# A change to a kernel

A Trainium2 kernel in raw Bass. Each change is traced through the code before it is run; then its result is given, and at the end why.

## The inputs

From the reference program:

~~~python
kernel_name = 'mk_conv_preact_d2_conv_nchw1024_r2_9e8e17'
~~~

The reference program's inputs, by name, type and shape:

~~~text
x: float32 [16, 512, 32, 32]
L0_conv_W: float32 [8, 64, 576]
L0_conv_b: float32 [8, 64]
L1_conv_conv1_w: float32 [128, 512]
L1_conv_conv1_b: float32 [128]
L1_conv_bn1_g: float32 [128]
L1_conv_bn1_b: float32 [128]
L1_conv_bn1_m: float32 [128]
L1_conv_bn1_v: float32 [128]
L1_conv_off_w: float32 [18, 128, 3, 3]
L1_conv_off_b: float32 [18]
L1_conv_dconv_w: float32 [128, 128, 3, 3]
L1_conv_dconv_b: float32 [128]
L1_conv_bn2_g: float32 [128]
L1_conv_bn2_b: float32 [128]
L1_conv_bn2_m: float32 [128]
L1_conv_bn2_v: float32 [128]
L1_conv_conv2_w: float32 [512, 128]
L1_conv_conv2_b: float32 [512]
L1_conv_bn3_g: float32 [512]
L1_conv_bn3_b: float32 [512]
L1_conv_bn3_m: float32 [512]
L1_conv_bn3_v: float32 [512]
~~~

## The kernel

This version passes the check below. Parts that the changes do not touch are left out, as marked.

~~~python
# ... lines 1 to 7 stand in the diff
    ACT = mybir.ActivationFunctionType
    IMAGES, CHANNELS, HEIGHT, WIDTH = 16, 512, 32, 32
    PIX = HEIGHT * WIDTH
    HALF = PIX // 2
    HROWS = HEIGHT // 2
    QUADS = CHANNELS // 128
    GROUPS = 8
    GIN = CHANNELS // GROUPS
    TAPS = 9
# ... lines 17 to 20 left out
    HPLANE = PITCH * (HEIGHT + 3)
    NDX = ROWS + PITCH
    CH = 128
    OFFS = 2 * TAPS
    CHUNKS = 2 * TAPS
    SLOTS = CHUNKS
    SHIFT = 7
    RING = 3
    TBUFS = 3
# ... lines 30 to 36 stand in the diff
        def sb(name, shape, dt):
# ... lines 38 to 44 stand in the diff
        norm1 = sb("norm1", [128, PIX], f32)
        diff = sb("diff", [128, NDX + 2 * ROWS], f32)
        h_sb = sb("h_sb", [128, HPLANE], f32)
        h_split = sb("h_split", [128, 2, HPLANE], f16)
        table_sb = sb("table_sb", [128, TBUFS, ROW], f32)
# ... lines 50 to 78 stand in the diff
        posf = sb("posf", [128, 8 * OFFS], f32)
        posg = sb("posg", [128, 8 * OFFS], f32)
# ... lines 81 to 87 stand in the diff
        pair_ps = banks[0:2]
# ... lines 89 to 95 stand in the diff
        def_ps = banks[6]
        out_ps = banks[7]
        weights_in = sem("weights_in")
        consts_in = sem("consts_in")
        pool_passed = sem("pool_passed")
        dve_passed = sem("dve_passed")
        pe_passed = sem("pe_passed")
        zeroed = sem("zeroed")
        w_high = sem("w_high")
        w_rounded = sem("w_rounded")
# ... lines 106 to 112 stand in the diff
        chain1 = sem("chain1")
        var1_done = sem("var1_done")
        root1_done = sem("root1_done")
        scale1_done = sem("scale1_done")
        norm1_done = sem("norm1_done")
        low1_done = sem("low1_done")
        stats2_done = sem("stats2_done")
        agg2_chain = sem("agg2_chain")
# ... lines 121 to 123 left out
        recip2 = sem("recip2")
# ... lines 125 to 127 left out
        w1_done = sem("w1_done")
# ... lines 129 to 131 left out
        conv_out = sem("conv_out")
        shuf_done = sem("shuf_done")
        mid_done = sem("mid_done")
        in_done = sem("in_done")
        h_done = sem("h_done")
        h_high = sem("h_high")
        h_low = sem("h_low")
# ... lines 139 to 147 left out
        gathered = [[sem(f"gathered{n}_{i}") for i in range(PER)] for n in range(RING)]
        lerp_y = sem("lerp_y")
        val_done = sem("val_done")
        valT_done = sem("valT_done")
        val_out = sem("val_out")
        def_done = sem("def_done")
        d_out = sem("d_out")
# ... lines 155 to 162 stand in the diff
            return max(total, 0) if isinstance(image, int) else total
        def landed(image, c):
# ... lines 165 to 184 stand in the diff
        SHIFT_SLOT = 15
        H_SLOT = 16
# ... lines 187 to 196 left out
        def plane(ap, row, col, nrows):
            v = ap[:, row * PITCH:(row + nrows) * PITCH]
            return v.rearrange("p (r c) -> p r c", c=PITCH)[:, :, col:col + WIDTH]
        def chunk_at(s, lag, t, tail, b):
            v = s - SHIFT - lag
# ... lines 202 to 218 stand in the diff
                                 (w2[:, :], w_out)):
# ... lines 220 to 246 stand in the diff
                if not b:
                    return
                pool.wait_ge(pos_done, count(1, t, 1))
                for n in range(TBUFS):
                    pool.wait_ge(tile_stored[n], count(16 * TILES // TBUFS, t, 16 * TILES // TBUFS))
                for c in range(CHUNKS):
                    half, k = divmod(c, TAPS)
# ... lines 254 to 262 stand in the diff
                                ap=ridx[:, u % 2, half * PER + i, k:k + 1].bitcast(u32), axis=0),
                        ).then_inc(gathered[c % RING][i], 16)
            pool.wait_ge(weights_in, 3 * 16)
            for g in range(POOL_GROUPS, GROUPS):
                nc.gpsimd.tensor_copy(wg[:, g, :, 0:GIN], raw_wg[:, g * TAPS * GIN:(g + 1) * TAPS * GIN]
                                      .rearrange("p (k o) -> p k o", o=GIN)).then_inc(w_high, 1)
            run(pool, step)
        @block.scalar
        def _(act):
            for dst, src in ((raw_wg[0:64, :], w_group), (raw_wg[64:128, :], w_group), (raw_wo, w_off)):
                act.dma_start(dst, src).then_inc(weights_in, 16)
            def batch_norms():
                act.wait_ge(consts_in, 16 * N_CONSTS)
                act.wait_ge(zeroed, 2)
                nc.scalar.activation(bn_tmp[:, :], bn_sb[:, :, 3], ACT.Sqrt, bias=eps_sb[:, 0:1]).then_inc(bn_sqrt, 1)
                act.wait_ge(bn_chain, 4)
            def value_out(image, c):
                act.wait_ge(valT_done, count(CHUNKS, image, c + 1))
                act.wait_ge(def_done, count(CHUNKS, image, c - 1))
# ... lines 282 to 338 stand in the diff
                    act.wait_ge(h_low, count(1, nxt, 0))
                    act.wait_ge(diff_done, count(3, nxt, 0))
                    for half in (0, 1):
                        act.wait_ge(in_done, count(2, nxt, half + 1))
                        nc.scalar.activation(
                            plane(h_sb[:, :], 1 + half * HROWS, 1, HROWS),
                            pair_ps[half][:, :].rearrange("p (r c) -> p r c", c=WIDTH), ACT.Relu,
                            bias=h_bias[:, 0:1], scale=bn_s[:, 0:1]).then_inc(h_done, 1)
                    act.wait_ge(h_done, count(2, nxt, 2))
                    act.wait_ge(off_done, count(1, nxt, 0))
                    nc.scalar.activation(h_split[:, 0, :], h_sb[:, :], ACT.Copy).then_inc(h_high, 1)
                def tile_to_sbuf(m):
                    act.wait_ge(tile_done, count(TILES, t, m + 1))
                    act.wait_ge(tile_stored[m % TBUFS], count(16 * TILES // TBUFS, t, 16 * (m // TBUFS)))
                    nc.scalar.activation(table_sb[:, m % TBUFS, :], shuf_ps[m % 2][:, :], ACT.Copy).then_inc(tile_out, 1)
                def offsets_out():
                    act.wait_ge(off_done, count(1, t, 1))
                    act.wait_ge(in_done, count(2, t, 2))
# ... lines 357 to 362 stand in the diff
                        conv_to_sbuf(new if s > NEXT_CONV else nxt, CONV_THEN[s - 1])
                    if a2 and s == H_SLOT:
                        h_out()
                    image, _, c = chunk_at(s, 3, t, tail, b)
                    if image is not None and c % TAPS == TAPS - 1:
# ... lines 368 to 372 left out
                    if a1 and s == ROOT1:
                        act.wait_ge(var1_done, count(1, new, 1))
# ... lines 375 to 382 left out
                    image, _, c = chunk_at(s, 1, t, tail, b)
                    if image is not None:
                        value_out(image, c)
                    for q in W1.get(s, ()) if a2 else ():
# ... lines 387 to 394 stand in the diff
                        apply1(APPLY[s])
                        high1(APPLY[s], 0)
                    if a1 and s in SUMS:
# ... lines 398 to 404 left out
        def _(dve):
# ... lines 406 to 409 left out
            nc.vector.memset(eps_sb[:, :], EPS).then_inc(zeroed, 1)
# ... lines 411 to 423 left out
            nc.vector.tensor_tensor(wo[:, :, OFFS:2 * OFFS], raw_wo.rearrange("p (k o) -> p k o", o=OFFS),
                                    wo[:, :, 0:OFFS], ALU.subtract).then_inc(w_low, 1)
            dve.wait_ge(bn_sqrt, 1)
            nc.vector.reciprocal(bn_t[:, :], bn_tmp[:, :]).then_inc(bn_chain, 1)
            dve.wait_ge(bn_chain, 1)
            nc.vector.tensor_tensor(bn_s[:, :], bn_t[:, :], bn_sb[:, :, 0], ALU.mult)
            nc.vector.tensor_tensor(bn_tmp[:, :], bn_sb[:, :, 4], bn_sb[:, :, 2], ALU.subtract).then_inc(bn_chain, 1)
            dve.wait_ge(bn_chain, 2)
            nc.vector.tensor_tensor(bn_t[:, :], bn_tmp[:, :], bn_s[:, :], ALU.mult).then_inc(bn_chain, 1)
            dve.wait_ge(bn_chain, 3)
            nc.vector.tensor_tensor(bn_t[:, :], bn_t[:, :], bn_sb[:, :, 1], ALU.add).then_inc(bn_chain, 1)
            def step(t, u, tail, b, a2, a1):
                nxt, new = t + 1, t + 2
                def interpolate(image, parity, c):
                    half, k = divmod(c, TAPS)
                    first = (c % RING) * PER
# ... lines 440 to 446 left out
                    dve.wait_ge(valT_done, count(CHUNKS, image, c - 1))
                    dve.wait_ge(lerp_y, count(CHUNKS, image, c + 1))
                    for i in range(PER):
                        r = rows[:, first + i, :]
                        op = nc.vector.scalar_tensor_tensor(
# ... lines 452 to 461 stand in the diff
                    nc.vector.tensor_scalar(gs1[:, 0:2, :].rearrange("p a b -> p (a b)"), stat1_ps, 1.0 / PIX, None,
                                            ALU.mult).then_inc(read1_done, 1)
                    dve.wait_ge(read1_done, count(1, new, 1))
                    nc.vector.tensor_tensor(gs1[:, 5, :], gs1[:, 0, :], gs1[:, 0, :], ALU.mult).then_inc(chain1, 1)
                    dve.wait_ge(chain1, count(2, new, 1))
                    nc.vector.tensor_tensor(gs1[:, 1, :], gs1[:, 1, :], gs1[:, 5, :], ALU.subtract)\
                      .then_inc(var1_done, 1)
                def scale1():
                    dve.wait_ge(root1_done, count(1, new, 1))
                    nc.vector.reciprocal(gs1[:, 3, :], gs1[:, 2, :]).then_inc(chain1, 1)
                    dve.wait_ge(chain1, count(2, new, 2))
                    nc.vector.scalar_tensor_tensor(gs1[:, 4, :], gs1[:, 0, :], -1.0, gs1[:, 3, :], ALU.mult,
                                                   ALU.mult).then_inc(scale1_done, 1)
                def low1(q):
                    for e in (0, 1):
                        p, o = slice(64 * e, 64 * e + 64), slice(64 - 64 * e, 128 - 64 * e)
                        dve.wait_ge(norm1_done, count(3 * QUADS, new, 3 * q + e + 2))
                        nc.vector.tensor_tensor(
# ... lines 480 to 528 stand in the diff
                    nc.vector.tensor_tensor(dy, h_sb[:, PITCH:PITCH + ROWS], h_sb[:, 0:ROWS], ALU.subtract)\
                      .then_inc(diff_done, 1)
# ... lines 531 to 536 stand in the diff
                    dve.wait_ge(pos_chain, count(8, t, 1))
# ... lines 538 to 546 left out
                    nc.vector.tensor_tensor(posf[:, :], posf[:, :], posg[:, :], ALU.subtract).then_inc(pos_chain, 1)
# ... lines 548 to 553 left out
                    nc.vector.scalar_tensor_tensor(row, yx[:, :, :, 0], float(PITCH), yx[:, :, :, 1], ALU.mult,
                                                   ALU.add).then_inc(pos_chain, 1)
                    dve.wait_ge(pos_chain, count(8, t, 8))
                    nc.vector.tensor_scalar(ridx[:, u % 2, :, :], row, float(PITCH + 1), None, ALU.add)
                    nc.vector.tensor_tensor(frac[:, u % 2, :, :, :].rearrange("p a b c -> p (a b c)"), pos[:, :],
                                            posf[:, :], ALU.subtract).then_inc(pos_done, 1)
                for s in range(SLOTS):
# ... lines 561 to 571 left out
                    image, back, c = chunk_at(s, 0, t, tail, b)
                    if image is not None:
                        interpolate(image, (u - back) % 2, c)
                    if a2 and s in STATS:
                        statistics2(STATS[s])
                    if a2 and s in VAR2:
# ... lines 578 to 585 stand in the diff
                        coordinates()
                    if a2 and s == H_SLOT + 1:
                        differences()
            run(dve, step)
        @block.tensor
        def _(pe):
            pe.wait_ge(consts_in, 16 * N_CONSTS)
            def transpose_values(image, c):
                pe.wait_ge(val_done, count(CHUNKS, image, c + 1))
                pe.wait_ge(val_out, count(CHUNKS, image, c))
# ... lines 596 to 598 left out
                op.then_inc(valT_done, 1)
            def deform(image, c):
                half, k = divmod(c, TAPS)
                pe.wait_ge(val_out, count(CHUNKS, image, c + 1))
                if k == 0:
# ... lines 604 to 615 stand in the diff
                    pe.wait_ge(w_low, 1)
                    pe.wait_ge(low1_done, count(2 * QUADS, image, 2 * q + 2))
                    pe.wait_ge(conv_out, count(2 * QUADS, image, 2 * q + half - 1))
                    if q == 1:
                        pe.wait_ge(h_done, count(2, image - 1, half + 1))
                for k in range(TAPS):
                    ky, kx = divmod(k, 3)
                    for e in (0, 1):
                        op = nc.tensor.matmul(pair_ps[half][64 * e:64 * e + 64, :],
                                              wg[:, 2 * q + e, k, part * GIN:(part + 1) * GIN],
                                              plane(split1[:, 2 * q + e, :], ky + half * HROWS, kx, HROWS),
# ... lines 627 to 646 stand in the diff
                if quarter == third == 0:
                    pe.wait_ge(bias_done, count(1, image, 1))
                    pe.wait_ge(h_high, count(1, image, 1))
                if quarter == 2 and third == 0:
                    pe.wait_ge(h_low, count(1, image, 1))
# ... lines 652 to 659 left out
            def step(t, u, tail, b, a2, a1):
                nxt, new = t + 1, t + 2
                def mean1():
                    pe.wait_ge(sums_done, count(2 * QUADS, new, 2 * QUADS))
                    pe.wait_ge(pos_done, count(1, t, 1))
# ... lines 665 to 698 stand in the diff
                        pe.wait_ge(mid_done, count(2 * QUADS, nxt, m + 1) if a2 else count(2 * QUADS, t, 2 * QUADS))
# ... lines 700 to 719 left out
                for s in range(SLOTS):
# ... lines 721 to 725 left out
                    if conv_of is not None and s in CONV_FIRST:
                        group_conv(conv_of, CONV_FIRST[s])
# ... lines 728 to 733 stand in the diff
                        shift_product()
                    if s < SLOTS - 1:
                        offsets_and_table(s, 1)
                    for q in IN_CONV.get(s, ()) if a2 else ():
# ... lines 738 to 747 left out
                        transpose_offsets()
# ... lines 749 to 762 stand in the diff
            for n in range(18):
                offset_fold[64 * half + 18 * part + n, 18 * half + n] = 1
    grid = np.zeros((128, 8, 9, 2), np.float32)
    for p in range(128):
        for i in range(8):
# ... lines 768 to 774 stand in the diff
           L1_conv_bn3_b, L1_conv_bn3_m, L1_conv_bn3_v):
    import numpy as np
    import concourse.bacc as bacc
# ... lines 778 to 798 stand in the diff
    args = [nc.dram_tensor(name, a.shape, mybir.dt.from_np(a.dtype), kind="ExternalInput").ap()
            for name, a in arrays.items()]
    tables = [nc.dram_tensor(f"table{n}", (9 * 128, 512), mybir.dt.float32, kind="Internal").ap() for n in (0, 1)]
    out = nc.dram_tensor("out", (16, 4, 128, 1024), mybir.dt.float32, kind="ExternalOutput").ap()
# ... lines 803 to 805 left out
~~~

## The check

Each version is built for the chip and then run in the instruction-level simulator with its race detector on. The run must end, and the outputs must be finite and agree with the reference within bounds. A version can fail by a data race, a semaphore race, a deadlock, NaN or inf, wrong values, a read of memory that it has not written, or a refusal by the build. The simulator fills memory that was never written with NaN and refuses most reads of bytes that still belong to an earlier tile. The race detector takes semaphore waits and drains, with what follows from them, as order. Queue order serves between TensorE's matmuls and transposes, except in the row-tile case below; on another engine it does not order a compute instruction's write after an earlier compute instruction's read, whatever the distance. It also counts as data races, when nothing orders them, two engines on one PSUM bank and 32-partition quadrant, reads included; two matmuls from different row tiles of one tiling mode into one bank and quadrant; and two Pool instructions in which different Q7 cores both read or both write the same 16 partitions, the cores being counted from each operand's start partition. A wait on an engine's compute instruction covers its earlier compute instructions. Most reads of SBUF or PSUM bytes last written under another tensor's name are refused, padding included.

## Change 1, to the kernel above

~~~diff
--- before.py
+++ after.py
@@ -1,7 +1,7 @@
 import concourse.bass as bass
 from concourse import mybir
 from contextlib import ExitStack
-def build_program(nc, x, w_group, b_group, w_in, w_off, b_off, w_def, w_out, bn, eye, blocks, offset_fold,
+def build_program(nc, x, w_group, b_group, w_in, w_off, b_off, w_def, w_out, bn, eye, blocks, halves, offset_fold,
                   grid, tables, out):
     f32, f16, i32, u32 = mybir.dt.float32, mybir.dt.float16, mybir.dt.int32, mybir.dt.uint32
     ALU = mybir.AluOpType
@@ -30,7 +30,8 @@
     PER = 4
     ROW = 4 * CH
     COLS = PIX // GIN
-    XBUFS = 4
+    XBUFS = 3
+    CYCLE = 6
     EPS = 1e-5
     ctx = ExitStack()
     with ctx:
@@ -38,7 +39,8 @@
             return ctx.enter_context(nc.sbuf_tensor("sb_" + name, shape, dt))
         def sem(name):
             return ctx.enter_context(nc.semaphore(name))
-        xs = sb("xs", [128, XBUFS, QUADS, PIX], f32)
+        xc = sb("xc", [128, QUADS, PIX], f32)
+        xl = sb("xl", [128, XBUFS, GROUPS, HALF], f32)
         split1 = sb("split1", [128, GROUPS, PLANE], f16)
         wg = sb("wg", [128, GROUPS, TAPS, 2 * GIN], f16)
         conv_sb = sb("conv_sb", [128, 2, PIX], f32)
@@ -50,29 +52,30 @@
         rows = sb("rows", [128, RING * PER, ROW], f32)
         val = sb("val", [128, 2, PER * CH], f32)
         valT = sb("valT", [128, 2, HALF], f32)
-        w1 = sb("w1", [128, QUADS * CH], f32)
-        w1_norm = sb("w1_norm", [128, QUADS * CH], f32)
+        w1 = sb("w1", [128, GROUPS * CH], f32)
+        w1_norm = sb("w1_norm", [128, GROUPS * CH], f32)
         wo = sb("wo", [128, TAPS, 64], f16)
         wd = sb("wd", [128, TAPS * CH], f32)
         w2 = sb("w2", [128, QUADS * 128], f32)
-        mid = sb("mid", [128, HALF], f32)
+        mid = sb("mid", [128, 2, HALF], f32)
         res = sb("res", [128, QUADS, HALF], f32)
         eye_sb = sb("eye_sb", [128, 128], f32)
         blocks_sb = sb("blocks_sb", [128, 128], f32)
+        halves_sb = sb("halves_sb", [128, 128], f32)
         ofold_sb = sb("ofold_sb", [128, 2 * OFFS], f32)
         grid_sb = sb("grid_sb", [128, 8 * OFFS], f32)
         bias0 = sb("bias0", [128, QUADS], f32)
         bias_off = sb("bias_off", [128, 1], f32)
         eps_sb = sb("eps_sb", [128, 1], f32)
-        bn_sb = sb("bn_sb", [128, 6, 5], f32)
-        bn_s = sb("bn_s", [128, 6], f32)
-        bn_t = sb("bn_t", [128, 6], f32)
-        bn_tmp = sb("bn_tmp", [128, 6], f32)
+        bn_sb = sb("bn_sb", [128, 2 + GROUPS, 5], f32)
+        bn_s = sb("bn_s", [128, 2 + GROUPS], f32)
+        bn_t = sb("bn_t", [128, 2 + GROUPS], f32)
+        bn_tmp = sb("bn_tmp", [128, 2 + GROUPS], f32)
         raw2 = sb("raw2", [128, 2, 6], f32)
         sums1 = sb("sums1", [128, 2, QUADS], f32)
-        mv2 = sb("mv2", [128, QUADS, 2], f32)
+        mv2 = sb("mv2", [128, GROUPS, 2], f32)
         gs1 = sb("gs1", [128, 6, QUADS], f32)
-        gs2 = sb("gs2", [128, 6, QUADS], f32)
+        gs2 = sb("gs2", [128, 6, GROUPS], f32)
         h_bias = sb("h_bias", [128, 1], f32)
         pos = sb("pos", [128, 8 * OFFS], f32)
         posi = sb("posi", [128, 8 * OFFS], i32)
@@ -81,7 +84,7 @@
         frac = sb("frac", [128, 2, 8, TAPS, 2], f32)
         ridx = sb("ridx", [128, 2, 8, TAPS], i32)
         dx, dy, dxy = diff[:, 0:NDX], diff[:, NDX:NDX + ROWS], diff[:, NDX + ROWS:NDX + 2 * ROWS]
-        offs_sb = w1_norm
+        offs_sb = w1_norm[:, 0:HALF]
         raw_wg = rows[:, :, :].rearrange("p a b -> p (a b)")[:, 0:GROUPS * TAPS * GIN]
         raw_wo = diff[:, 0:TAPS * OFFS]
         banks = [ctx.enter_context(nc.psum_tensor(f"bank{n}", [128, 512], f32)) for n in range(8)]
@@ -89,7 +92,7 @@
         shuf_ps = (banks[2], banks[5])
         small_ps = banks[3]
         stat1_ps = small_ps[:, 0:2 * QUADS]
-        stat2_ps = small_ps[:, 2 * QUADS:4 * QUADS]
+        stat2_ps = small_ps[:, 2 * QUADS:2 * QUADS + 2 * GROUPS]
         shift_ps = small_ps[:, 32:33]
         offT_ps = small_ps[:, 64:64 + 8 * OFFS]
         valT_ps = banks[4]
@@ -106,7 +109,8 @@
         w_low = sem("w_low")
         bn_chain = sem("bn_chain")
         bn_sqrt = sem("bn_sqrt")
-        x_loaded = [[sem(f"x_loaded{p}{q}") for q in range(QUADS)] for p in (0, 1)]
+        xc_loaded = [sem(f"xc_loaded{q}") for q in range(QUADS)]
+        xl_loaded = [sem(f"xl_loaded{q}") for q in range(QUADS)]
         sums_done = sem("sums_done")
         mean1_done = sem("mean1_done")
         read1_done = sem("read1_done")
@@ -155,8 +159,8 @@
         out_done = sem("out_done")
         relu_done = sem("relu_done")
         sum_done = sem("sum_done")
-        stored = [sem(f"stored{n}") for n in range(QUADS)]
-        N_CONSTS = 11
+        stored = [sem(f"stored{n}") for n in (0, 1)]
+        N_CONSTS = 12
         POOL_GROUPS = 5
         def count(per, image, n):
             total = image * per + n
@@ -165,20 +169,25 @@
             return count(16 * CHUNKS // RING, image, 16 * (c // RING + 1))
         def run(eng, step):
             for t in (-2, -1, 0, 1):
-                step(t, t % XBUFS, t >= 1, t >= 0, t >= -1, True)
-            with eng.Fori(0, (IMAGES - 4) // XBUFS) as j:
-                for k in range(2, 2 + XBUFS):
-                    step(XBUFS * j + k, k % XBUFS, True, True, True, True)
-            step(IMAGES - 2, (IMAGES - 2) % XBUFS, True, True, True, False)
-            step(IMAGES - 1, (IMAGES - 1) % XBUFS, True, True, False, False)
-            step(IMAGES, IMAGES % XBUFS, True, False, False, False)
+                step(t, t % CYCLE, t >= 1, t >= 0, t >= -1, True)
+            with eng.Fori(0, (IMAGES - 4) // CYCLE) as j:
+                for k in range(2, 2 + CYCLE):
+                    step(CYCLE * j + k, k % CYCLE, True, True, True, True)
+            step(IMAGES - 2, (IMAGES - 2) % CYCLE, True, True, True, False)
+            step(IMAGES - 1, (IMAGES - 1) % CYCLE, True, True, False, False)
+            step(IMAGES, IMAGES % CYCLE, True, False, False, False)
         CONV_FIRST = {3: 7, 4: 8, 5: 9, 6: 10, 7: 11, 8: 13, 9: 14, 12: 1, 13: 3}
         CONV_THEN = {2: 6, 7: 12, 9: 15, 11: 0, 12: 2, 16: 4, 17: 5}
         NEXT_CONV = 11
         SHUFFLE = {5: (1, 0), 6: (1, 1), 8: (2, 0), 9: (2, 1), 10: (3, 0), 11: (3, 1), 15: (0, 0), 16: (0, 1)}
         NEXT_SHUFFLE = 12
         STATS = {2: 0, 7: 1, 10: 2, 12: 3}
-        PARTS2 = (slice(0, 3), slice(3, 4))
+        PARTS2 = (slice(0, 6), slice(6, 8))
+        OUT_END = {9: 0, 10: 2, 11: 4, 12: 6}
+        OUT_MID = {10: 1, 11: 3, 12: 5, 13: 7}
+        RELU_FIRST = {10: 0, 11: 2, 12: 4, 13: 6}
+        RELU_THEN = {10: 1, 11: 3, 12: 5, 13: 7}
+        RESIDUAL = {11: 0, 12: 1, 13: 2, 14: 3}
         MEAN2, VAR2, ROOT2, SCALE2 = (11, 13), (11, 13), (11, 13), (12, 14)
         W1 = {13: (0, 1, 2), 14: (3,)}
         IN_CONV = {14: (0, 1), 15: (2, 3)}
@@ -202,17 +211,12 @@
             if v >= 0:
                 return (t, 0, v) if b else (None, 0, 0)
             return (t - 1, 1, v + CHUNKS) if tail and v + CHUNKS >= 0 else (None, 0, 0)
-        def outputs_at(s, lag, t, tail, b):
-            for q in range(QUADS):
-                image, back, c = chunk_at(s, lag + q, t, tail, b)
-                if image is not None and c % TAPS == TAPS - 1:
-                    yield image, back, c // TAPS, q
         block = ctx.enter_context(nc.Block())
         @block.sync
         def _(sp):
             def load_constants():
                 sp.wait_ge(zeroed, 1)
-                for dst, src in ((blocks_sb[:, :], blocks), (bias0[:, :], b_group), (bn_sb[:, :, :], bn),
+                for dst, src in ((blocks_sb[:, :], blocks), (halves_sb[:, :], halves), (bias0[:, :], b_group), (bn_sb[:, :, :], bn),
                                  (w1[:, :], w_in), (bias_off[0:OFFS, :], b_off),
                                  (bias_off[64:64 + OFFS, :], b_off), (eye_sb[:, :], eye),
                                  (ofold_sb[:, :], offset_fold), (grid_sb[:, :], grid), (wd[:, :], w_def),
@@ -220,27 +224,41 @@
                     sp.dma_start(dst, src).then_inc(consts_in, 16)
             def step(t, u, tail, b, a2, a1):
                 new = t + 2
+                def load_shuffled(q):
+                    for half in (0, 1):
+                        src = x[bass.ds(new, 1), q, :, half * HALF:(half + 1) * HALF]
+                        sp.dma_start(xl[64 * half:64 * half + 64, (u + 2) % XBUFS, 2 * q:2 * q + 2, :],
+                                     src.rearrange("a (e c) n -> (a c) e n", e=2)).then_inc(xl_loaded[q], 16)
                 if a1:
-                    sp.wait_ge(sum_done, count(2 * QUADS, t - 2, 2 * QUADS))
-                    sp.wait_ge(sums_done, count(2 * QUADS, t, 2 * QUADS))
                     for q in range(QUADS):
-                        sp.dma_start(xs[:, (u + 2) % XBUFS, q, :], x[bass.ds(new, 1), q].rearrange("a p n -> (a p) n"))\
-                          .then_inc(x_loaded[u % 2][q], 16)
+                        sp.wait_ge(norm1_done, count(3 * QUADS, new, 3 * (q + 1 - QUADS)))
+                        sp.dma_start(xc[:, q, :], x[bass.ds(new, 1), q].rearrange("a p n -> (a p) n"))\
+                          .then_inc(xc_loaded[q], 16)
                 if not a2:
                     if a1:
                         load_constants()
+                if a1 and not tail:
+                    for q in range(QUADS):
+                        load_shuffled(q)
                 for s in range(SLOTS):
                     for m in [tile_at(s, place) for place in TABLE.get(s, ())] if b else ():
                         sp.wait_ge(tile_out, count(TILES, t, m + 1))
                         sp.dma_start(tables[u % 2][m * 128:(m + 1) * 128, :], table_sb[:, m % TBUFS, :])\
                           .then_inc(tile_stored[m % TBUFS], 16)
-                    for image, _, half, q in outputs_at(s, 5, t, tail, b):
-                        sp.wait_ge(sum_done, count(2 * QUADS, image, half * QUADS + q + 1))
-                        dst = out[bass.ds(image, 1), q].rearrange("a p n -> (a p) n")
-                        sp.dma_start(dst[:, half * HALF:(half + 1) * HALF], res[:, q, :]).then_inc(stored[q], 16)
+                    if tail and s in RESIDUAL:
+                        pair = RESIDUAL[s]
+                        sp.wait_ge(sum_done, count(GROUPS, t - 1, 2 * pair + 2))
+                        for half in (0, 1):
+                            dst = out[bass.ds(t - 1, 1), pair, :, half * HALF:(half + 1) * HALF]
+                            first = 2 * pair % QUADS
+                            sp.dma_start(dst.rearrange("a (e c) n -> (a c) e n", e=2),
+                                         res[64 * half:64 * half + 64, first:first + 2, :])\
+                              .then_inc(stored[pair % 2], 16)
+                        if a1:
+                            load_shuffled(pair)
             run(sp, step)
-            for q in range(QUADS):
-                sp.wait_ge(stored[q], 16 * IMAGES * 2)
+            for n in (0, 1):
+                sp.wait_ge(stored[n], 64 * IMAGES)
         @block.gpsimd
         def _(pool):
             def step(t, u, tail, b, a2, a1):
@@ -254,9 +272,6 @@
                     pool.wait_ge(val_done, count(CHUNKS, t, c - RING + 1))
                     pool.sem_inc(pool_passed, 1)
                     for i in range(PER):
-                        if i == 2:
-                            pool.wait_ge(valT_done, count(CHUNKS, t, c - 2))
-                            pool.sem_inc(pool_passed, 1)
                         pool.indirect_dma_start(
                             out=rows[:, (c % RING) * PER + i, :], out_offset=None, in_=tables[u % 2],
                             in_offset=bass.IndirectOffsetOnAxis(
@@ -282,57 +297,60 @@
                 nc.scalar.activation(valT[:, c % 2, :], valT_ps[:, :], ACT.Copy).then_inc(val_out, 1)
             def deform_out(image, half):
                 act.wait_ge(def_done, count(CHUNKS, image, TAPS * (half + 1)))
-                act.wait_ge(out_done, count(2 * QUADS, image, half * QUADS))
-                nc.scalar.activation(mid[:, :], def_ps[:, :], ACT.Identity, bias=bn_t[:, 1:2],
+                act.wait_ge(out_done, count(GROUPS, image, 0))
+                nc.scalar.activation(mid[:, half, :], def_ps[:, :], ACT.Identity, bias=bn_t[:, 1:2],
                                      scale=bn_s[:, 1:2]).then_inc(d_out, 1)
-            def relu_out(image, half, q):
-                act.wait_ge(out_done, count(2 * QUADS, image, half * QUADS + q + 1))
-                act.wait_ge(stored[q], count(32, image, 16 * half))
-                nc.scalar.activation(res[:, q, :], out_ps[:, :], ACT.Relu, bias=bn_t[:, 2 + q:3 + q],
-                                     scale=bn_s[:, 2 + q:3 + q]).then_inc(relu_done, 1)
+            def relu_out(image, g):
+                act.wait_ge(out_done, count(GROUPS, image, g + 1))
+                if g % 2 == 0:
+                    act.wait_ge(stored[g // 2 % 2], count(64, image, 32 * (g // 4)))
+                nc.scalar.activation(res[:, g % QUADS, :], out_ps[:, :], ACT.Relu, bias=bn_t[:, 2 + g:3 + g],
+                                     scale=bn_s[:, 2 + g:3 + g]).then_inc(relu_done, 1)
             def conv_to_sbuf(image, n):
                 q, half, part = n // 4, n // 2 % 2, n % 2
                 if part == 0:
                     return
                 act.wait_ge(conv_done, count(2 * QUADS, image, 2 * q + half + 1))
                 act.wait_ge(shuf_done, count(2 * QUADS, image, 2 * q - 2))
-                nc.scalar.activation(conv_sb[:, q % 2, half * HALF:(half + 1) * HALF], pair_ps[half][:, :],
+                by_place = conv_sb[:, q % 2, :].rearrange("p (j h c) -> p c h j", h=2, j=COLS // 2)
+                nc.scalar.activation(by_place[:, half * (GIN // 2):(half + 1) * (GIN // 2)],
+                                     pair_ps[half][:, :].rearrange("p (c h j) -> p c h j", h=2, j=COLS // 2),
                                      ACT.Identity, bias=bias0[:, q:q + 1]).then_inc(conv_out, 1)
             def step(t, u, tail, b, a2, a1):
                 nxt, new = t + 1, t + 2
-                un = (u + 2) % XBUFS
                 def sum1(q, n):
-                    act.wait_ge(x_loaded[u % 2][q], (new - u % 2) * 8 + 16)
+                    act.wait_ge(xc_loaded[q], count(16, new, 16))
                     if q == n == 0:
                         act.wait_ge(low1_done, count(2 * QUADS, new, 0))
                         act.wait_ge(mean1_done, count(1, new, 0))
                     act.wait_ge(sums_done, count(2 * QUADS, new, 2 * q + n))
-                    nc.scalar.activation(norm1[:, :], xs[:, un, q, :], (ACT.Identity, ACT.Square)[n],
+                    nc.scalar.activation(norm1[:, :], xc[:, q, :], (ACT.Identity, ACT.Square)[n],
                                          accum_out=sums1[:, n, q:q + 1]).then_inc(sums_done, 1)
                 def apply1(q):
                     act.wait_ge(scale1_done, count(1, new, 1))
                     act.wait_ge(low1_done, count(2 * QUADS, new, 2 * q))
-                    nc.scalar.activation(norm1[:, :], xs[:, un, q, :], ACT.Identity, bias=gs1[:, 4, q:q + 1],
+                    nc.scalar.activation(norm1[:, :], xc[:, q, :], ACT.Identity, bias=gs1[:, 4, q:q + 1],
                                          scale=gs1[:, 3, q:q + 1]).then_inc(norm1_done, 1)
                 def high1(q, e):
                     act.wait_ge(conv_done, count(2 * QUADS, nxt, 2 * q + 2))
                     p = slice(64 * e, 64 * e + 64)
                     nc.scalar.activation(
                         plane(split1[p, 2 * q + e, :], 1, 1, HEIGHT),
-                        xs[p, un, q, :].rearrange("p (r c) -> p r c", c=WIDTH), ACT.Identity,
+                        xc[p, q, :].rearrange("p (r c) -> p r c", c=WIDTH), ACT.Identity,
                         bias=gs1[p, 4, q:q + 1], scale=gs1[p, 3, q:q + 1]).then_inc(norm1_done, 1)
                 def root2(part):
-                    quads = PARTS2[part]
+                    groups = PARTS2[part]
                     act.wait_ge(var2_done, count(2, nxt, part + 1))
-                    nc.scalar.activation(gs2[:, 2, quads], gs2[:, 1, quads], ACT.Sqrt, bias=eps_sb[:, 0:1])\
+                    nc.scalar.activation(gs2[:, 2, groups], gs2[:, 1, groups], ACT.Sqrt, bias=eps_sb[:, 0:1])\
                       .then_inc(root2_done, 1)
                 def scale_w1(q):
                     act.wait_ge(scale2_done, count(2, nxt, 1 + q // 3))
                     act.wait_ge(in_done, count(2, nxt, 0))
                     act.wait_ge(offT_done, count(1, t, 1))
-                    w = slice(q * CH, (q + 1) * CH)
-                    nc.scalar.activation(w1_norm[:, w], w1[:, w], ACT.Identity, scale=gs2[:, 3, q:q + 1])\
-                      .then_inc(w1_done, 1)
+                    for g in (2 * q, 2 * q + 1):
+                        w = slice(g * CH, (g + 1) * CH)
+                        op = nc.scalar.activation(w1_norm[:, w], w1[:, w], ACT.Identity, scale=gs2[:, 3, g:g + 1])
+                    op.then_inc(w1_done, 1)
                 def h_out():
                     act.wait_ge(bias_done, count(1, nxt, 1))
                     act.wait_ge(tile_done, count(TILES, nxt, 0))
@@ -357,6 +375,8 @@
                     nc.scalar.activation(offs_sb[:, :], small_ps[:, :], ACT.Identity, bias=bias_off[:, 0:1])\
                       .then_inc(off_out, 1)
                 for s in range(SLOTS):
+                    if tail and s in RELU_FIRST:
+                        relu_out(t - 1, RELU_FIRST[s])
                     if s == 0 and a2:
                         conv_to_sbuf(nxt, CONV_THEN[SLOTS - 1])
                     if s - 1 in CONV_THEN and (a1 if s > NEXT_CONV else a2):
@@ -387,8 +407,8 @@
                         scale_w1(q)
                     if a2 and s in ROOT2:
                         root2(ROOT2.index(s))
-                    for image, _, half, q in outputs_at(s, 4, t, tail, b):
-                        relu_out(image, half, q)
+                    if tail and s in RELU_THEN:
+                        relu_out(t - 1, RELU_THEN[s])
                     if b and tile_at(s, 1) is not None:
                         tile_to_sbuf(tile_at(s, 1))
                     if a1 and s in APPLY:
@@ -452,10 +472,9 @@
                             val[:, c % 2, i * CH:(i + 1) * CH], r[:, CH:2 * CH],
                             frac[:, parity, half * PER + i, k, 1:2], r[:, 0:CH], ALU.mult, ALU.add)
                     op.then_inc(val_done, 1)
-                def add_residual(image, buf, half, q):
-                    dve.wait_ge(relu_done, count(2 * QUADS, image, half * QUADS + q + 1))
-                    nc.vector.tensor_tensor(res[:, q, :], res[:, q, :],
-                                            xs[:, buf, q, half * HALF:(half + 1) * HALF], ALU.add)\
+                def add_residual(image, buf, g):
+                    dve.wait_ge(relu_done, count(GROUPS, image, g + 1))
+                    nc.vector.tensor_tensor(res[:, g % QUADS, :], res[:, g % QUADS, :], xl[:, buf, g, :], ALU.add)\
                       .then_inc(sum_done, 1)
                 def variance1():
                     dve.wait_ge(mean1_done, count(1, new, 1))
@@ -480,49 +499,54 @@
                             plane(split1[o, 2 * q + e, :], 1, 1, HEIGHT),
                             norm1[p, :].rearrange("p (r c) -> p r c", c=WIDTH),
                             plane(split1[p, 2 * q + e, :], 1, 1, HEIGHT), ALU.subtract).then_inc(low1_done, 1)
-                def add_shuffled(image, buf, q, half):
-                    dve.wait_ge(shuf_done, count(2 * QUADS, image, 2 * q + half + 1))
-                    h = slice(half * HALF, (half + 1) * HALF)
-                    nc.vector.tensor_tensor(xs[:, buf, q, h], shuf_ps[half][:, :], xs[:, buf, q, h], ALU.add)\
+                def add_shuffled(image, buf, q, part):
+                    if part == 0:
+                        dve.wait_ge(xl_loaded[q], count(32, image, 32))
+                    dve.wait_ge(shuf_done, count(2 * QUADS, image, 2 * q + part + 1))
+                    dst = xl[:, buf, 2 * q:2 * q + 2, part * (HALF // 2):(part + 1) * (HALF // 2)]
+                    nc.vector.tensor_tensor(dst, shuf_ps[part].rearrange("p (e n) -> p e n", e=2), dst, ALU.add)\
                       .then_inc(mid_done, 1)
                 def statistics2(q):
                     dve.wait_ge(mid_done, count(2 * QUADS, nxt, 2 * q + 2))
-                    for a in (0, 1):
-                        op = nc.vector.bn_stats(raw2[:, a, :], xs[:, (u + 1) % XBUFS, q, a * HALF:(a + 1) * HALF])
+                    for e in (0, 1):
+                        op = nc.vector.bn_stats(raw2[:, e, :], xl[:, (u + 1) % XBUFS, 2 * q + e, :])
                     op.then_inc(agg2_chain, 1)
                     dve.wait_ge(agg2_chain, count(2 * QUADS, nxt, 2 * q + 1))
                     dve.wait_ge(mean2_done, count(2, nxt, 0))
                     dve.sem_inc(dve_passed, 1)
-                    nc.vector.bn_aggr(mv2[:, q, :], raw2[:, :, :]).then_inc(agg2_chain, 1)
+                    for e in (0, 1):
+                        op = nc.vector.bn_aggr(mv2[:, 2 * q + e, :], raw2[:, e:e + 1, :])
+                    op.then_inc(agg2_chain, 1)
                     dve.wait_ge(agg2_chain, count(2 * QUADS, nxt, 2 * q + 2))
-                    nc.vector.scalar_tensor_tensor(mv2[:, q, 1:2], mv2[:, q, 0:1], mv2[:, q, 0:1], mv2[:, q, 1:2],
-                                                   ALU.mult, ALU.add).then_inc(stats2_done, 1)
+                    for g in (2 * q, 2 * q + 1):
+                        op = nc.vector.scalar_tensor_tensor(mv2[:, g, 1:2], mv2[:, g, 0:1], mv2[:, g, 0:1],
+                                                            mv2[:, g, 1:2], ALU.mult, ALU.add)
+                    op.then_inc(stats2_done, 1)
                 def variance2(part):
-                    quads = PARTS2[part]
+                    groups = PARTS2[part]
                     dve.wait_ge(mean2_done, count(2, nxt, part + 1))
-                    nc.vector.tensor_copy(gs2[:, 0:2, quads], stat2_ps.rearrange("p (q m) -> p m q", m=2)[:, :, quads])\
+                    nc.vector.tensor_copy(gs2[:, 0:2, groups],
+                                          stat2_ps.rearrange("p (q m) -> p m q", m=2)[:, :, groups])\
                       .then_inc(read2_done, 1)
                     dve.wait_ge(read2_done, count(2, nxt, part + 1))
-                    nc.vector.tensor_tensor(gs2[:, 5, quads], gs2[:, 0, quads], gs2[:, 0, quads], ALU.mult)\
+                    nc.vector.tensor_tensor(gs2[:, 5, groups], gs2[:, 0, groups], gs2[:, 0, groups], ALU.mult)\
                       .then_inc(square2, 1)
                     dve.wait_ge(square2, count(2, nxt, part + 1))
-                    nc.vector.tensor_tensor(gs2[:, 1, quads], gs2[:, 1, quads], gs2[:, 5, quads], ALU.subtract)\
+                    nc.vector.tensor_tensor(gs2[:, 1, groups], gs2[:, 1, groups], gs2[:, 5, groups], ALU.subtract)\
                       .then_inc(var2_done, 1)
                 def scale2(part):
-                    quads = PARTS2[part]
+                    groups = PARTS2[part]
                     dve.wait_ge(root2_done, count(2, nxt, part + 1))
-                    nc.vector.reciprocal(gs2[:, 3, quads], gs2[:, 2, quads]).then_inc(recip2, 1)
+                    nc.vector.reciprocal(gs2[:, 3, groups], gs2[:, 2, groups]).then_inc(recip2, 1)
                     dve.wait_ge(recip2, count(2, nxt, part + 1))
-                    nc.vector.scalar_tensor_tensor(gs2[:, 4, quads], gs2[:, 0, quads], -1.0, gs2[:, 3, quads],
+                    nc.vector.scalar_tensor_tensor(gs2[:, 4, groups], gs2[:, 0, groups], -1.0, gs2[:, 3, groups],
                                                    ALU.mult, ALU.mult).then_inc(scale2_done, 1)
                 def bias_of_h():
                     dve.wait_ge(shift_done, count(1, nxt, 1))
                     nc.vector.tensor_scalar(h_bias[:, :], shift_ps, bn_s[:, 0:1], bn_t[:, 0:1], ALU.mult, ALU.add)\
                       .then_inc(bias_done, 1)
                 def differences():
-                    dve.wait_ge(h_high, count(1, nxt, 1))
-                    nc.vector.tensor_tensor(h_split[:, 1, :], h_sb[:, :], h_split[:, 0, :], ALU.subtract)\
-                      .then_inc(h_low, 1)
+                    dve.wait_ge(h_done, count(2, nxt, 2))
                     dve.wait_ge(tile_done, count(TILES, nxt, 0))
                     nc.vector.tensor_tensor(dx, h_sb[:, 1:NDX + 1], h_sb[:, 0:NDX], ALU.subtract)\
                       .then_inc(diff_done, 1)
@@ -531,6 +555,9 @@
                     dve.wait_ge(diff_done, count(3, nxt, 1))
                     nc.vector.tensor_tensor(dxy, dx[:, PITCH:PITCH + ROWS], dx[:, 0:ROWS], ALU.subtract)\
                       .then_inc(diff_done, 1)
+                    dve.wait_ge(h_high, count(1, nxt, 1))
+                    nc.vector.tensor_tensor(h_split[:, 1, :], h_sb[:, :], h_split[:, 0, :], ALU.subtract)\
+                      .then_inc(h_low, 1)
                 def coordinates():
                     dve.wait_ge(offT_done, count(1, t, 1))
                     nc.vector.tensor_tensor(pos[:, :], offT_ps[:, :], grid_sb[:, :], ALU.add).then_inc(pos_chain, 1)
@@ -578,8 +605,9 @@
                         variance2(VAR2.index(s))
                     if a2 and s in SCALE2:
                         scale2(SCALE2.index(s))
-                    for image, back, half, q in outputs_at(s, 5, t, tail, b):
-                        add_residual(image, (u - back) % XBUFS, half, q)
+                    if tail and s in RESIDUAL:
+                        for g in (2 * RESIDUAL[s], 2 * RESIDUAL[s] + 1):
+                            add_residual(t - 1, (u - 1) % XBUFS, g)
                     if a1 and s - 1 in APPLY:
                         low1(APPLY[s - 1])
                     if b and s == COORDINATES:
@@ -604,12 +632,14 @@
                     pe.wait_ge(d_out, count(2, image, half))
                 nc.tensor.matmul(def_ps[:, :], wd[:, k * CH:(k + 1) * CH], valT[:, c % 2, :], start=k == 0,
                                  stop=k == TAPS - 1).then_inc(def_done, 1)
-            def out_conv(image, half, q):
-                if q == 0:
-                    pe.wait_ge(d_out, count(2, image, half + 1))
-                pe.wait_ge(relu_done, count(2 * QUADS, image, half * QUADS + q))
-                nc.tensor.matmul(out_ps[:, :], w2[:, q * 128:(q + 1) * 128], mid[:, :], start=True, stop=True)\
-                  .then_inc(out_done, 1)
+            def out_conv(image, g):
+                if g == 0:
+                    pe.wait_ge(d_out, count(2, image, 2))
+                pe.wait_ge(relu_done, count(GROUPS, image, g))
+                for half in (0, 1):
+                    op = nc.tensor.matmul(out_ps[64 * half:64 * half + 64, :], w2[:, g * GIN:(g + 1) * GIN],
+                                          mid[:, half, :], start=True, stop=True)
+                op.then_inc(out_done, 1)
             def group_conv(image, n):
                 q, half, part = n // 4, n // 2 % 2, n % 2
                 if part == 0:
@@ -627,20 +657,15 @@
                                               start=part == k == 0, stop=part == 1 and k == TAPS - 1)
                 if part == 1:
                     op.then_inc(conv_done, 1)
-            def shuffle(image, q, half):
+            def shuffle(image, q, part):
                 pe.wait_ge(conv_out, count(2 * QUADS, image, 2 * q + 2))
-                pe.wait_ge(mid_done, count(2 * QUADS, image, 2 * q + half - 1))
-                if q == 1 and half == 0:
+                pe.wait_ge(mid_done, count(2 * QUADS, image, 2 * q + part - 1))
+                if q == 1 and part == 0:
                     pe.wait_ge(tile_out, count(TILES, image - 1, TILES))
-                pe.sem_inc(pe_passed, 1)
-                for jj in range(COLS // 2):
-                    for e in (0, 1):
-                        j = half * (COLS // 2) + jj
-                        op = nc.tensor.matmul(
-                            shuf_ps[half][64 * e:64 * e + 64, jj * GIN:(jj + 1) * GIN],
-                            conv_sb[64 * e:64 * e + 64, q % 2, j:j + COLS * (GIN - 1) + 1:COLS],
-                            eye_sb[64 * e:64 * e + 64, 64 * e:64 * e + 64],
-                            start=True, stop=True)
+                dst = shuf_ps[part].rearrange("p (e j o) -> p j e o", e=2, o=GIN)
+                for jj in range(COLS // 4):
+                    j = part * (COLS // 4) + jj
+                    op = nc.tensor.transpose(dst[:, jj], conv_sb[:, q % 2, j * 128:(j + 1) * 128], eye_sb[:, :])
                 op.then_inc(shuf_done, 1)
             def offset_conv(image, quarter, third):
                 part = quarter // 2
@@ -665,34 +690,35 @@
                     nc.tensor.matmul(stat1_ps, blocks_sb[:, :], sums1[:, :, :].rearrange("p a b -> p (a b)"),
                                      start=True, stop=True).then_inc(mean1_done, 1)
                 def mean2(part):
-                    quads = PARTS2[part]
-                    pe.wait_ge(stats2_done, count(QUADS, nxt, quads.stop))
+                    groups = PARTS2[part]
+                    pe.wait_ge(stats2_done, count(QUADS, nxt, groups.stop // 2))
                     if part == 1:
                         pe.wait_ge(read2_done, count(2, nxt, 1))
                     elif a1:
                         pe.wait_ge(read1_done, count(1, new, 1))
                     else:
                         pe.wait_ge(pos_done, count(1, t, 1))
-                    nc.tensor.matmul(stat2_ps[:, 2 * quads.start:2 * quads.stop], blocks_sb[:, :],
-                                     mv2[:, quads, :].rearrange("p a b -> p (a b)"), start=True, stop=True)\
+                    nc.tensor.matmul(stat2_ps[:, 2 * groups.start:2 * groups.stop], halves_sb[:, :],
+                                     mv2[:, groups, :].rearrange("p a b -> p (a b)"), start=True, stop=True)\
                       .then_inc(mean2_done, 1)
                 def in_conv(q):
                     pe.wait_ge(w1_done, count(QUADS, nxt, q + 1))
-                    for half in (0, 1):
-                        if q == 0 and a1:
-                            pe.wait_ge(conv_out, count(2 * QUADS, new, 1 + half))
-                        elif q == 0:
-                            pe.wait_ge(conv_out, count(2 * QUADS, nxt, 2 * QUADS - 1 + half))
-                        op = nc.tensor.matmul(pair_ps[half][:, :], w1_norm[:, q * CH:(q + 1) * CH],
-                                              xs[:, (u + 1) % XBUFS, q, half * HALF:(half + 1) * HALF],
-                                              start=q == 0, stop=q == QUADS - 1)
-                        if q == QUADS - 1:
-                            op.then_inc(in_done, 1)
+                    for g in (2 * q, 2 * q + 1):
+                        for half in (0, 1):
+                            if g == 0 and a1:
+                                pe.wait_ge(conv_out, count(2 * QUADS, new, 1 + half))
+                            elif g == 0:
+                                pe.wait_ge(conv_out, count(2 * QUADS, nxt, 2 * QUADS - 1 + half))
+                            p = slice(64 * half, 64 * half + 64)
+                            op = nc.tensor.matmul(pair_ps[half][:, :], w1_norm[p, g * CH:(g + 1) * CH],
+                                                  xl[p, (u + 1) % XBUFS, g, :], start=g == 0, stop=g == GROUPS - 1)
+                            if g == GROUPS - 1:
+                                op.then_inc(in_done, 1)
                 def shift_product():
                     pe.wait_ge(scale2_done, count(2, nxt, 2))
-                    for q in range(QUADS):
-                        op = nc.tensor.matmul(shift_ps, w1[:, q * CH:(q + 1) * CH], gs2[:, 4, q:q + 1], start=q == 0,
-                                              stop=q == QUADS - 1)
+                    for g in range(GROUPS):
+                        op = nc.tensor.matmul(shift_ps, w1[0:64, g * CH:(g + 1) * CH], gs2[0:64, 4, g:g + 1],
+                                              start=g == 0, stop=g == GROUPS - 1)
                     op.then_inc(shift_done, 1)
                 def table_tile(m):
                     if m < 2:
@@ -728,6 +754,8 @@
                     image, _, c = chunk_at(s, 1, t, tail, b)
                     if image is not None:
                         transpose_values(image, c)
+                    if tail and s in OUT_MID:
+                        out_conv(t - 1, OUT_MID[s])
                     if a1 and s == MEAN1:
                         mean1()
                     if a2 and s == SHIFT_SLOT:
@@ -749,14 +777,16 @@
                     image, _, c = chunk_at(s, 2, t, tail, b)
                     if image is not None:
                         deform(image, c)
-                    for image, _, half, q in outputs_at(s, 3, t, tail, b):
-                        out_conv(image, half, q)
+                    if tail and s in OUT_END:
+                        out_conv(t - 1, OUT_END[s])
                     offsets_and_table(s, 3)
             run(pe, step)
 def constants():
     import numpy as np
     eye = np.eye(128, dtype=np.float32)
     blocks = np.kron(np.eye(8, dtype=np.float32), np.full((16, 16), 1 / 16, np.float32))
+    halves = np.kron(np.ones((2, 2), np.float32), np.kron(np.eye(4, dtype=np.float32),
+                                                          np.full((16, 16), 1 / 32, np.float32)))
     offset_fold = np.zeros((128, 36), np.float32)
     for half in (0, 1):
         for part in (0, 1):
@@ -768,7 +798,7 @@
             for k in range(9):
                 y, x = divmod(i * 128 + p, 32)
                 grid[p, i, k] = (y + k // 3 - 1, x + k % 3 - 1)
-    return eye, blocks, offset_fold, grid.reshape(128, -1)
+    return eye, blocks, halves, offset_fold, grid.reshape(128, -1)
 def kernel(x, L0_conv_W, L0_conv_b, L1_conv_conv1_w, L1_conv_conv1_b, L1_conv_bn1_g, L1_conv_bn1_b, L1_conv_bn1_m,
            L1_conv_bn1_v, L1_conv_off_w, L1_conv_off_b, L1_conv_dconv_w, L1_conv_dconv_b, L1_conv_bn2_g,
            L1_conv_bn2_b, L1_conv_bn2_m, L1_conv_bn2_v, L1_conv_conv2_w, L1_conv_conv2_b, L1_conv_bn3_g,
@@ -778,21 +808,23 @@
     from concourse.bass_utils import run_bass_kernel_spmd
     def wide(*vectors):
         return np.stack([np.asarray(v).reshape(-1, 128).T for v in vectors], axis=-1)
-    eye, blocks, offset_fold, grid = constants()
+    def both(*vectors):
+        return np.stack([np.tile(np.asarray(v).reshape(-1, 64).T, (2, 1)) for v in vectors], axis=-1)
+    eye, blocks, halves, offset_fold, grid = constants()
     bn = np.concatenate([
         wide(L1_conv_bn1_g, L1_conv_bn1_b, L1_conv_bn1_m, L1_conv_bn1_v, L1_conv_conv1_b),
         wide(L1_conv_bn2_g, L1_conv_bn2_b, L1_conv_bn2_m, L1_conv_bn2_v, L1_conv_dconv_b),
-        wide(L1_conv_bn3_g, L1_conv_bn3_b, L1_conv_bn3_m, L1_conv_bn3_v, L1_conv_conv2_b)], axis=1)
+        both(L1_conv_bn3_g, L1_conv_bn3_b, L1_conv_bn3_m, L1_conv_bn3_v, L1_conv_conv2_b)], axis=1)
     arrays = {
         "x": np.asarray(x).reshape(16, 4, 128, 1024),
         "w_group": np.asarray(L0_conv_W).reshape(8, 64, 64, 9).transpose(2, 0, 3, 1).reshape(64, -1),
         "b_group": np.asarray(L0_conv_b).reshape(4, 128).T,
-        "w_in": np.asarray(L1_conv_conv1_w).T.reshape(4, 128, 128).transpose(1, 0, 2).reshape(128, -1),
+        "w_in": np.tile(np.asarray(L1_conv_conv1_w).T.reshape(8, 64, 128).transpose(1, 0, 2).reshape(64, -1), (2, 1)),
         "w_off": np.asarray(L1_conv_off_w).reshape(18, 128, 9).transpose(1, 2, 0).reshape(128, -1),
         "b_off": np.asarray(L1_conv_off_b).reshape(18, 1),
         "w_def": np.asarray(L1_conv_dconv_w).reshape(128, 128, 9).transpose(1, 2, 0).reshape(128, -1),
         "w_out": np.asarray(L1_conv_conv2_w).T,
-        "bn": bn, "eye": eye, "blocks": blocks, "offset_fold": offset_fold, "grid": grid,
+        "bn": bn, "eye": eye, "blocks": blocks, "halves": halves, "offset_fold": offset_fold, "grid": grid,
     }
     arrays = {name: np.ascontiguousarray(a) for name, a in arrays.items()}
     nc = bacc.Bacc("TRN2", target_bir_lowering=False, num_devices=1)
~~~

### Trace

1. The hunks, in order.
- `halves` is a new input, and `N_CONSTS` goes from 11 to 12.
- `XBUFS` becomes 3 and `CYCLE` 6. `xs` splits into `xc` (one image) and `xl` (three images, two 64-partition halves).
- `w1`, `w1_norm`, `mid`, `bn_*`, `mv2` and `gs2` grow. `offs_sb` becomes a slice and `stat2_ps` widens.
- `x_loaded[2][4]` becomes `xc_loaded[4]` and `xl_loaded[4]`. `stored` shrinks to two semaphores.
- `run` steps by 6. `OUT_*`, `RELU_*` and `RESIDUAL` replace `outputs_at`.
- SP has new loads and new stores. Pool loses a wait on `valT_done` in the gather.
- ACT: `mid` per half, `relu_out` per group, permuted `conv_sb`, two `w1_norm` writes per `q`.
- DVE: residual, shuffle add, statistics and the order inside `differences` change.
- PE: `out_conv`, `shuffle`, `mean2`, `in_conv` and `shift_product` change. The host arrays follow.

2. Loop counts: (16 - 4)//6 = 2, so the loop covers t = 2..13, followed by 14, 15 and 16. For t = -2, u = 4 and (u+2)%3 = 0, the slot of image 0. At t = 1, image 3 goes to slot 0, which is where image t-1 = 0 lies. `CYCLE` is divisible by both 2 and 3, so table parity and `xl` slot both hold.

3. Space. The omitted definitions must be inferred: plane reads need 34 columns and 34 rows, and the tables have 9*128 rows, giving PITCH 34, PLANE 1156 and ROWS 1152. Bytes per partition:
- `xc` 16384, `xl` 49152, `split1` 18496, `wg` 18432, `conv_sb` 8192, `norm1` 4096, `diff` 13960, `h_sb` plus `h_split` 9520, `table_sb` 6144, `rows` 24576: 168952.
- `val`, `valT`, `w1` and `w1_norm` 16384, `wo` 1152, `wd` 4608, `w2` 2048, `mid` 4096, `res` 8192: 205432.
- `eye`, `blocks` and `halves` 1536, fold and grid 720, small vectors about 780, position tensors 2304, `frac` and `ridx` 1728: about 212500.

The Trainium skill's SBUF page leaves 208 KiB, or 212992, after the descriptor scratch. Rounding each tensor to 32 bytes adds about 270. On these inferred sizes it fits, but narrowly.

4. Shuffle values. A source pixel is 512*half + 16*c + 8*h + j. `by_place` puts it at j*128 + h*64 + 32*half + c. A transpose of 128 columns gives partition 64*h + channel and free index (e, o). `dst[:, jj]` sends that to e*256 + jj*64 + o. The old code put conv[o, 16*i + 8*h + jj] at partition i and pixel 512*h + 64*jj + o, so the result agrees with `xl[64*h + i, ..., 2q+e, ...]`. The `(e c) -> c e` load uses the same layout. Both transpose operands are fp32 in SBUF and the output is fp32 in PSUM.

5. Statistics and weights. `halves` averages a 16-channel block over both partition halves with 1/32. `stat2_ps` occupies columns 8..23, clear of `shift_ps` at 32. `scale_w1` for q = 0..2 needs groups 0..5, which is `PARTS2[0]`; q = 3 needs 6..7. `shift_product` takes one 64-row copy only, so nothing is counted twice. The second `bn_stats` waits for the earlier `agg2_chain` before overwriting `raw2`. Values close.

6. PSUM in the new matmuls. Does `in_conv` put different row tiles into one bank? Half 0 uses rows 0..63 into `pair_ps[0]`, half 1 rows 64..127 into `pair_ps[1]`, so the banks are separate. `out_conv` has K = 128 and writes partitions 0..63 and 64..127 of `out_ps`: different column tiles, different quadrants, and `start` clears only its own quadrants, by the skill's PSUM page. Closed.

7. Output pipeline. Chunk 17 is deformed at s = 8 and copied to `mid` at s = 9; `out_conv(0)` is at the end of 9, `relu_out(0)` at 10, `out_conv(1)` in 10, `relu_out(1)` at the end of 10, the residual at 11. `relu_out(4)` waits `stored[0]` for 64*image + 32, which the pair-0 store of slot 11 supplies. The final 64*16 matches four DMAs of 16 per image and semaphore. No cycle appears.

8. `xc_loaded`: can the load of image 1 meet the wait of image 0? SP waits `norm1_done` for `3 * (q + 1 - QUADS)` beyond 12*new; for new = 1 that is 3, 6, 9, 12. Those come from ACT instructions after `sum1` waited `xc_loaded[q]`. Ordered.

9. `xl_loaded`: the same question. Each `load_shuffled(q)` issues two DMAs, +32 per image. The consumer is `dve.wait_ge(xl_loaded[q], count(32, image, 32))`, so image 0 waits for 32.
In steady state the load of image n+1 follows `sp.wait_ge(sum_done, ...)` in slots 11..14 of step n-1. `shuffle(n, 1..3)` sits in slots 5..11, and the adds appear to follow nearby; their exact dispatch lines are left out. That looks ordered.
The start has another path: `if a1 and not tail:` loads images 0, 1 and 2 in steps -2, -1 and 0 with no wait on DVE's use of the semaphore.

10. By hand at the start. In step -2 SP issues both `xl` DMAs of image 0 for every q. In step -1 SP waits only `norm1_done` up to 12, no tables are stored because b is false, and it issues image 1 on the same `xl_loaded[q]`. `norm1_done` = 12 says ACT normalised image 0 from `xc`; `low1` works on `norm1` and `split1`. Neither reads `xl`.
DVE's wait on `xl_loaded[1]` for image 0 belongs to `shuffle(0, 1)`, in step -1 from slot 5. PE must first run the q = 1 convolution, which starts at slots 3..6 of that step. All `apply1`/`low1` work for image 0 has its slots in step -2. So nothing puts that DVE wait before SP's second pair of DMAs.
Four DMAs of 16 can then be adding to one semaphore, and 32 may come from a mixture of images 0 and 1.

11. Does queue order rescue it? The skill's DMA page says completion is not FIFO per issuing engine, and that two in-flight DMAs sharing a semaphore can pass a wait before the earlier one has landed. The old code used two parities, and waited `sums_done` for image t before reusing a parity; both protections are gone for `xl`. The finding stands for q = 1..3.

12. Remaining places. The removed Pool wait leaves `val_done` for c - RING + 1, which follows DVE's use of the ring slot. `differences` now waits `h_done` directly and still waits `h_high` before `h_low`. `mid` is rewritten only after all eight `out_done` of the previous image. These close.

13. Forecast: layouts, banks and slot order hold, and space is narrow but fits on inferred sizes. The first fault expected is the shared `xl_loaded[q]`, where image 1's increments can satisfy image 0's wait. Being an ordering fault on the semaphore itself, it should be reported as a semaphore race, ahead of any stale-data symptom.

Verdict before the run: it fails with a semaphore race (chance of passing: 17 in 100).

### Result

The version failed with a semaphore race.

~~~text
SemaphoreRace: SP (I-89) increments semaphore 115:xl_loaded0 from 32 to 48 and is not ordered after DVE (I-6923)'s wait for it >= 32, which can be met by SP (I-73) (incremented it to 16), SP (I-74) (incremented it to 32) and also by SP (I-74) (incremented it to 32) and this update: on hardware the wait may pass after either.
~~~

## Trying a fix

Step 10 found it. SP (I-73, I-74) load image 0, I-89 begins image 1; DVE (I-6923) wants 32. Step 11 wrongly left out q = 0: every `xl_loaded[q]` needs mending. SP must wait on `mid_done` of the preceding image, after the table stores that its shuffles need.

~~~diff
--- before.py
+++ after.py
@@ -238,7 +238,4 @@
                     if a1:
                         load_constants()
-                if a1 and not tail:
-                    for q in range(QUADS):
-                        load_shuffled(q)
                 for s in range(SLOTS):
                     for m in [tile_at(s, place) for place in TABLE.get(s, ())] if b else ():
@@ -257,4 +254,8 @@
                         if a1:
                             load_shuffled(pair)
+                    elif a1 and s in RESIDUAL:
+                        pair = RESIDUAL[s]
+                        sp.wait_ge(mid_done, count(2 * QUADS, t + 1, 2 * pair + 1))
+                        load_shuffled(pair)
             run(sp, step)
             for n in (0, 1):
~~~

The count 2 * pair + 1 marks DVE's first shuffle add, after its `xl_loaded` wait; step -2 clamps to 0. From step 1 on, `statistics2` precedes the residual in DVE's order, so `sum_done` already orders the load. Deadlock is the new risk: in step 0, tile stores precede the loads, and later steps wait there for later DVE work. Faults hidden behind this one remain the larger doubt. Chance of passing: 70 in 100.

The patched version passed the check.

The passing run supports the cause; the patched version was not run on a chip. The patch cures the fault: SP's added wait puts each start-up load after DVE's wait for the preceding image. The loads of images 1 and 2 are no longer issued ahead of that wait; for image 0 the counts clamp to 0 and SP has no table store in step -2, so its loads keep their place in SP's order. That "tile stores precede the loads" in step 0 is a guess: `TABLE` is left out, and any store in a slot after 11 follows the load of slot 11.

## Why change 1 failed

The deciding rule: an increment that a wait did not count is safe if it is ordered after the wait, or after the increments that the wait counted; the next image's load was ordered after neither. Before the change, two parities of `x_loaded` and a `sums_done` wait protected these lines. A chip could be harmed: by the Trainium skill's DMA page, the wait can pass before the earlier data has landed, giving stale reads.

The trace in hindsight. The forecast was right, and steps 9 to 11 decided it, apart from step 11's limit to q = 1..3. Step 10 is false in "which starts at slots 3..6 of that step": `CONV_THEN` lists 17: 5, and 5 // 4 is q = 1, so by that table it starts one step earlier; the conclusion holds. Step 3 inferred PITCH from left-out lines, and its doubt is settled, since the version was built. Step 9 called the steady state orderly on left-out dispatch lines; the printed `STATS` and `RESIDUAL` slots bear it out, since `statistics2` waits for both adds of its q before DVE reaches that pair's residual. Step 10's `APPLY` slots also rest on left-out lines.

To carry over. When loads are moved ahead of a consumer and share one semaphore across images, check that each later load is ordered after the consumer's own wait or after the increments which that wait counts, including in the start-up steps that skip the steady-state waits.
